# A change to a kernel

A Trainium2 kernel in raw Bass. Each change is traced through the code before it is run; then its result is given, and at the end why.

## The inputs

From the reference program:

~~~python
kernel_name = 'mk_gnn_resnorm_d4_gnn_r32_1f9c45'
~~~

The reference program's inputs, by name, type and shape:

~~~text
x: float32 [3125, 32]
src: int32 [53125]
dst: int32 [53125]
edge_attr_10: float32 [53125, 10]
edge_attr_3: float32 [53125, 3]
edge_attr_32: float32 [53125, 32]
edge_weight: float32 [53125]
L0_gnn_W1a: float32 [32, 128]
L0_gnn_b1a: float32 [128]
L0_gnn_W2a: float32 [128, 32]
L0_gnn_b2a: float32 [32]
L0_gnn_W1b: float32 [32, 128]
L0_gnn_b1b: float32 [128]
L0_gnn_W2b: float32 [128, 32]
L0_gnn_b2b: float32 [32]
L1_gnn_W1: float32 [10, 16]
L1_gnn_W2: float32 [16, 896]
L3_gnn_W_gat: float32 [32, 256]
L3_gnn_att_src: float32 [8, 32]
L3_gnn_att_dst: float32 [8, 32]
L3_gnn_bias_gat: float32 [32]
L3_gnn_w1: float32 [32, 128]
L3_gnn_b1: float32 [128]
L3_gnn_w2: float32 [128, 32]
L3_gnn_b2: float32 [32]
L3_gnn_g1: float32 [32]
L3_gnn_be1: float32 [32]
L3_gnn_g2: float32 [32]
L3_gnn_be2: float32 [32]
~~~

## The kernel

This version passes the check below. Parts that the changes do not touch are left out, as marked.

~~~python
from contextlib import ExitStack
import numpy as np
import concourse.bass as bass
from concourse import mybir
ALU = mybir.AluOpType
ACT = mybir.ActivationFunctionType
F32 = mybir.dt.float32
BF16 = mybir.dt.bfloat16
F16 = mybir.dt.float16
I32 = mybir.dt.int32
AX = mybir.AxisListType
N, E, D = 3125, 53125, 32
HID = 128
HEADS = 8
P = 128
TILES = 8
GROUP = P * TILES
# ... lines 18 to 21 left out
NB = -(-(N + 1 + P) // P)
NT = NB * P
# ... lines 24 to 26 left out
CH = 2
QUARTS, NARROW = 4, 32
assert NG % 2 == 0 and NB % CH == 0
MUL, MOUT, FEAT = 16, 8, 80
# ... lines 31 to 38 left out
        self.nc, self.ctx, self.ins = nc, ctx, ins
# ... lines 40 to 49 left out
    def sb(self, name, shape, dt=F32, ctx=None):
        return (ctx or self.ctx).enter_context(self.nc.sbuf_tensor(name, shape, dt))
    def ps(self, name, ctx, shape=(P, 512), dt=F32):
        return ctx.enter_context(self.nc.psum_tensor(name, list(shape), dt))
# ... lines 54 to 129 left out
def act_match_at(act, t, at, row, g, off, step):
    step(act.activation(off[:].rearrange("p u e -> p (u e)"), row[:], ACT.Square, bias=t.node_neg[:, bass.ds(g, 1)]))
    return act.activation(at[:].rearrange("p u e -> p e u"), off[:].rearrange("p u e -> p (u e)").rearrange(
        "p (e u) -> p e u", u=TILES), ACT.Relu, bias=1.0, scale=-1.0)
def act_match_of(act, t, of, g, off, step):
    for u in range(TILES):
        ins = act.activation(off[:, u, :], t.iota_f[:], ACT.Square,
                             bias=t.rel_neg[:, bass.ds(g, 1), u:u + 1].rearrange("p g u -> p (g u)"))
    step(ins)
    return act.activation(of[:], off[:], ACT.Relu, bias=1.0, scale=-1.0)
# ... lines 140 to 153 left out
def setup(k, t):
# ... lines 155 to 157 left out
    with ExitStack() as ctx:
# ... lines 159 to 161 left out
        loads = [
            (t.ident[:], ins["ident"]), (t.tri[:], ins["tri"]), (t.spill[:], ins["spill"]),
# ... lines 164 to 188 left out
def windows(k, t):
# ... lines 190 to 194 left out
    with ExitStack() as ctx:
# ... lines 196 to 207 left out
        part = k.sb("win_part", [P, 1], F32, ctx)
        block = ctx.enter_context(nc.Block())
        @block.sync
        def _(sp):
# ... lines 212 to 220 left out
            sp.dma_start(t.first[:], ins["first"]).then_inc(loaded, 16)
# ... lines 222 to 232 left out
        def _(dve):
# ... lines 234 to 252 left out
            step(dve, dve.tensor_copy(t.first16[:], t.first[:, 0:1]))
# ... lines 254 to 265 left out
            step(dve, dve.tensor_scalar(part[:], t.spill[:], -float(SPILL), None, ALU.add))
            step(dve, dve.tensor_scalar(t.node[:], lo, part[:, 0:1], None, ALU.add))
# ... lines 268 to 272 left out
def mlp(k, tag, xT_name, xT_ap, nets, prepare=None):
    nc = k.nc
    n = len(nets)
    loaded = k.sem(f"{tag}_loaded")
    hid_done, relu_done = k.sems(f"{tag}_hid", n), k.sems(f"{tag}_relu", n)
    out_done, add_done = k.sems(f"{tag}_out", n), k.sems(f"{tag}_add", n)
    with ExitStack() as ctx:
        w1 = [k.sb(f"{tag}_w1_{i}", [D, HID], F32, ctx) for i in range(n)]
# ... lines 281 to 290 stand in the diff
        def _(sp):
            if xT_ap is None:
                sp.dma_start(xT[:], k.ins[xT_name]).then_inc(loaded, 16)
            for i, (a, b, c, d, _) in enumerate(nets):
                sp.dma_start(w1[i][:], k.ins[a]).then_inc(loaded, 16)
                sp.dma_start(b1[i][:], k.ins[b].rearrange("(h o) -> h o", o=1)).then_inc(loaded, 16)
                sp.dma_start(w2[i][:], k.ins[c]).then_inc(loaded, 16)
                sp.dma_start(b2[i][:], k.ins[d].partition_broadcast(P)).then_inc(loaded, 16)
        @block.tensor
# ... lines 300 to 336 stand in the diff
        rest = k.sb("l0t_rest", [P, 2, NB, D], F32, ctx)
        block = ctx.enter_context(k.nc.Block())
        @block.sync
        def _(sp):
            sp.dma_start(rows_of(t.h2), h2[:]).then_inc(stored, 16)
# ... lines 342 to 347 left out
def l0_edges_general(k, t, ctx):
    nc, ins = k.nc, k.ins
    loaded, tick, sp_tick = k.sems("l0_loaded", 2), k.sem("l0_tick"), k.sem("l0_sp_tick")
    gathered, mul_done, mm_done = k.sems("l0_gathered", 4), k.sems("l0_mul", 4), k.sems("l0_mm", 4)
# ... lines 352 to 362 left out
    before = k.sb("l0_before", [P, TILES, P], F32, ctx)
# ... lines 364 to 368 left out
    ps = [k.ps(f"l0_ps{q}", ctx, (P, 2, QUAD, 2 * D)) for q in range(4)]
# ... lines 370 to 403 left out
        def add(s, q, u):
            b, c = q // 2, QUAD * (q % 2) + u
            pool.indirect_dma_start(
                out=table[s][:], out_offset=bass.IndirectOffsetOnAxis(ap=to[s][b][:, c:c + 1], axis=0),
                in_=rows[q][:, side[s], u, :], in_offset=None, compute_op=ALU.add).then_inc(added[s], 16)
# ... lines 409 to 440 left out
    def _(dve):
        for q in range(4):
            dve.sem_inc(mul_done[q], 1)
        with dve.Fori(0, NITER) as i:
            for b in range(2):
# ... lines 446 to 466 left out
                for half in range(2):
                    q, c = 2 * b + half, QUAD * half
# ... lines 469 to 474 left out
    def _(act):
# ... lines 476 to 479 left out
        with act.Fori(0, NITER) as i:
            for b in range(2):
# ... lines 482 to 485 left out
                for half in range(2):
                    q = 2 * b + half
                    act.wait_ge(mm_done[q], i + 2)
                    act.wait_ge(rows_free[q], i + 1)
                    act.copy(rows[q][:], ps[q][:]).then_inc(rows_ready[q], 1)
# ... lines 491 to 505 left out
def l0_edges_windows(k, t, ctx):
# ... lines 507 to 510 left out
    fetched, sig_done, mul_done, mm_done = k.sem("w0_fetched"), k.sem("w0_sig"), k.sem("w0_mul"), k.sem("w0_mm")
    part_done, rest_done, ranked = k.sems("w0_part", 3), k.sems("w0_rest", 2), k.sem("w0_ranked")
    hid_done, relu_done = k.sem("w0_hid"), k.sem("w0_relu")
# ... lines 514 to 521 left out
    assert BC * CHUNKS == BLOCKS
# ... lines 523 to 527 left out
    w1 = k.sb("w0_w1", [TILES * 10, TILES * MUL], F32, ctx)
# ... lines 529 to 542 left out
    p_fetch, p_src, p_dst, p_hid = (k.ps(f"w0_p_{name}", ctx) for name in ("fetch", "src", "dst", "hid"))
# ... lines 544 to 548 left out
    def _(sp):
# ... lines 550 to 562 left out
        for u in range(TILES):
            sp.dma_start(w1[u * 10:(u + 1) * 10, u * MUL:(u + 1) * MUL], ins["L1_W1"]).then_inc(wts, 16)
# ... lines 565 to 609 left out
    def _(dve):
        dve.memset(blank16[:], 0.0).then_inc(dve_step, 1)
        dve.memset(w1[:], 0.0).then_inc(dve_step, 1)
        def pick(b, c):
            for j in range(BC):
                ins_ = dve.tensor_scalar(oh[c][:, j, :], row_s[b][:], t.node_id[:, c * BC + j:c * BC + j + 1], None,
                                         ALU.is_equal)
            ins_.then_inc(oh_done, 1)
# ... lines 618 to 621 left out
        for c in range(CHUNKS):
            pick(0, c)
        match_at(0)
        with dve.Fori(0, NITER) as i:
            for b in range(2):
# ... lines 627 to 632 left out
                def ahead(c):
                    dve.wait_ge(oh_used, g * CHUNKS + (c + 1))
                    pick(1 - b, c)
# ... lines 636 to 654 left out
                step(dve.scalar_tensor_tensor(
                    out=away[:], in0=p_rank, scalar=t.first[:, 1:2],
# ... lines 657 to 661 left out
    def _(act):
        act.sem_inc(rows_free, 1)
        act.sem_inc(rows_ready, 1)
        act.sem_inc(relu_done, 1)
        def sigmoid(g, b, turn):
            act.wait_ge(loaded[b], turn * (16 * LOADS))
            act.activation(msg[b][:, :, D:2 * D], feat[b][:].rearrange("p (u d) -> p u d", d=D),
                           ACT.Sigmoid).then_inc(sig_done, 1)
        def squares(g, rows, neg):
            for u in range(TILES):
                ins_ = act.activation(off[:, u, :], rows(u), ACT.Square,
                                      bias=neg[:, bass.ds(g, 1), u:u + 1].rearrange("p g u -> p (g u)"))
            ins_.then_inc(act_step, 1)
        def match_eq(g, b):
            squares(g, lambda u: row_s[b][:, u * P:(u + 1) * P], t.src_neg)
            act.wait_ge(act_step, g * 2 + 1)
            act.activation(eq[b][:], off[:], ACT.Relu, bias=1.0, scale=-1.0).then_inc(eq_done, 1)
        def match_of(g, b):
            squares(g, lambda u: t.lanes16[:], t.rel_neg)
            act.wait_ge(act_step, g * 2 + 2)
            act.activation(of[b][:], off[:], ACT.Relu, bias=1.0, scale=-1.0).then_inc(of_done, 1)
# ... lines 683 to 686 left out
        with act.Fori(0, NITER) as i:
            for b in range(2):
# ... lines 689 to 691 left out
                act.copy(parts[b][:, 0], msg[b][:]).then_inc(part_done[0], 1)
                act.wait_ge(hid_done, g + 1)
                act.activation(t.hid[:, bass.ds(g * TILES, TILES), :],
                               p_hid[:, 0:TILES * MUL].rearrange("p (u c) -> p u c", c=MUL), ACT.Relu,
                               scale=HID_SCALE).then_inc(relu_done, 1)
                act.wait_ge(rest_done[0], g + 1)
                act.copy(parts[b][:, 1], rest[0][:]).then_inc(part_done[1], 1)
# ... lines 699 to 701 left out
                act.copy(parts[b][:, 2], rest[1][:]).then_inc(part_done[2], 1)
# ... lines 703 to 710 left out
                act.copy(rows_s[b][:], p_src[:].rearrange("p (u d) -> p u d", d=2 * D)).then_inc(rows_ready, 1)
    @block.tensor
    def _(pe):
# ... lines 714 to 738 left out
        def hidden(b, nth):
            pe.wait_ge(relu_done, nth)
            pe.matmul(p_hid[:, 0:TILES * MUL], emb[b][:], w1[:], start=True, stop=True).then_inc(hid_done, 1)
# ... lines 742 to 746 left out
        with pe.Fori(0, NITER) as i:
            for b in range(2):
# ... lines 749 to 766 left out
                pe.matmul(p_dst[:, 0:2 * D], t.ident[:], cur[b][:], start=False, stop=True).then_inc(mm_done, 1)
# ... lines 768 to 854 left out
def l1_edges_general(k, t, ctx):
# ... lines 856 to 859 left out
    turned, hid_done, turn_copied, relu_done = k.sem("l1_turned"), k.sem("l1_hid"), k.sem("l1_turn_copied"), k.sem("l1_relu")
    g_done, prod_done, sum_done = k.sem("l1_g"), k.sem("l1_prod"), k.sem("l1_sum")
    tanh_done, msg_done = k.sem("l1_tanh"), k.sem("l1_msg")
    mm_done, rows_ready, rows_free = k.sems("l1_mm", 4), k.sems("l1_rows", 4), k.sems("l1_rows_free", 4)
# ... lines 864 to 873 left out
    w1 = k.sb("l1_w1", [10, MUL], F32, ctx)
# ... lines 875 to 880 left out
    hid = [k.sb(f"l1_hid{i}", [P, QUAD, MUL], F32, ctx) for i in range(2)]
# ... lines 882 to 888 left out
    p_turn, p_hid, p_sum = (k.ps(f"l1_p{n}", ctx) for n in ("turn", "hid", "sum"))
# ... lines 890 to 896 left out
    def _(sp):
# ... lines 898 to 904 left out
        sp.dma_start(w1[:], ins["L1_W1"]).then_inc(wts, 16)
# ... lines 906 to 927 left out
        def add(q, u):
            b, c = q // 2, QUAD * (q % 2) + u
            pool.indirect_dma_start(
                out=t.l1_dst[:], out_offset=bass.IndirectOffsetOnAxis(ap=to[b][:, c:c + 1], axis=0),
                in_=rows[q][:, u, :], in_offset=None, compute_op=ALU.add).then_inc(added, 16)
# ... lines 933 to 958 left out
    def _(dve):
# ... lines 960 to 979 left out
        first = [0]
        def first_step(ins_):
            first[0] += 1
            ins_.then_inc(dve_step, 1)
            dve.wait_ge(dve_step, first[0])
        dots(0, 0, 0, 32 * QUAD, first_step)
        with dve.Fori(0, NITER) as i:
            for q in range(4):
                b, half, c = q // 2, q % 2, QUAD * (q % 2)
# ... lines 989 to 994 left out
                def multiply(u):
                    n = i * (4 * QUAD) + (q * QUAD + u)
                    dve.wait_ge(g_done, n + 1)
                    dve.tensor_tensor(prod[u][:], p_g[u % 2][:, :, 0:HALF].rearrange("p a (x c) -> p a x c", c=MUL),
                                      over(hid[q % 2][:, u, :].unsqueeze(1).unsqueeze(1), [P, 2, HALF // MUL, MUL]),
                                      ALU.mult).then_inc(prod_done, 1)
# ... lines 1001 to 1005 left out
                dve.wait_ge(relu_done, i * 4 + (q + 1))
# ... lines 1007 to 1038 left out
    def _(act):
# ... lines 1040 to 1051 left out
        def turn(nth, n):
            act.wait_ge(hid_done, n)
            act.activation(hid[nth % 2][:].rearrange("p t c -> p (t c)"), p_hid[:, 0:QUAD * MUL], ACT.Relu,
                           scale=HID_SCALE).then_inc(relu_done, 1)
            act.wait_ge(turned, n)
            act.copy(featT[nth % 2][0:FEAT], p_turn[0:FEAT, :]).then_inc(turn_copied, 1)
# ... lines 1058 to 1060 left out
        with act.Fori(0, NITER) as i:
            for q in range(4):
# ... lines 1063 to 1069 left out
                act.copy(rows[q][:], p_sum[:, 0:QUAD * D].rearrange("p (t d) -> p t d", d=D)).then_inc(rows_ready[q], 1)
    @block.tensor
    def _(pe):
# ... lines 1073 to 1075 left out
        def turn(q, nth, feat_turn):
            b, c = q // 2, q % 2
            for u in range(QUAD):
                mm = pe.matmul(p_hid[:, u * MUL:(u + 1) * MUL], emb[b][:, (c * QUAD + u) * P:(c * QUAD + u + 1) * P],
                               w1[:], start=True, stop=True)
            mm.then_inc(hid_done, 1)
            pe.wait_ge(dots_done[q], feat_turn)
            pe.wait_ge(comps_done[q], feat_turn)
            for u in range(QUAD):
                mm = pe.transpose(p_turn[0:FEAT, u * P:(u + 1) * P],
                                  feat[nth % 2][:, u].rearrange("p s f -> p (s f)"), t.ident[:])
            mm.then_inc(turned, 1)
# ... lines 1088 to 1119 left out
def l1_edges_windows(k, t, ctx):
# ... lines 1121 to 1125 left out
    turned, turn_copied, g_done, prod_done, sum_done = (
        k.sem("w1_turned"), k.sem("w1_turn_copied"), k.sem("w1_g"), k.sem("w1_prod"), k.sem("w1_sum"))
    act_step, pool_step = k.sem("w1_act"), k.sem("w1_pool")
    tanh_done, msg_done, mm_done, dve_step = k.sem("w1_tanh"), k.sem("w1_msg"), k.sem("w1_mm"), k.sem("w1_dve")
# ... lines 1130 to 1184 left out
    def _(pool):
# ... lines 1186 to 1190 left out
        def messages(i, q):
            g, c = i * 2 + q // 2, QUAD * (q % 2)
            turn = i * 4 + (q + 1)
# ... lines 1194 to 1196 left out
            pool.wait_ge(mm_done, turn)
# ... lines 1198 to 1202 left out
            pool.wait_ge(tanh_done, turn)
# ... lines 1204 to 1241 left out
    def _(dve):
# ... lines 1243 to 1264 left out
        def match_at(g, b, turn):
            dve.wait_ge(loaded[b], turn * (16 * LOADS))
            dve.tensor_scalar(at[b][:].rearrange("p u e -> p (u e)"), row[b][:], t.lane[:, 0:1], None,
                              ALU.is_equal).then_inc(at_done, 1)
        first = [0]
        def first_step(ins_):
            first[0] += 1
            ins_.then_inc(dve_step, 1)
            dve.wait_ge(dve_step, first[0])
        match_at(0, 0, 1)
        dots(0, 0, 0, 16 * QUAD, 1, first_step)
        with dve.Fori(0, NITER) as i:
            for q in range(4):
                b, half, c = q // 2, q % 2, QUAD * (q % 2)
# ... lines 1279 to 1284 left out
                def multiply(u):
                    n = i * (4 * QUAD) + (q * QUAD + u)
                    dve.wait_ge(g_done, n * 2 + 2)
                    dve.tensor_tensor(prod[u][:], p_g[u % 2][:, :, 0:HALF].rearrange("p a (x c) -> p a x c", c=MUL),
                                      over(t.hid[:, bass.ds(n, 1), :].unsqueeze(1), [P, 2, HALF // MUL, MUL]),
                                      ALU.mult).then_inc(prod_done, 1)
# ... lines 1291 to 1319 left out
    def _(act):
# ... lines 1321 to 1324 left out
        def place(q, nth):
            act.wait_ge(fetched, nth)
            act.copy(xg[q][:, :, 1, :], p_fetch[q % 2][:, 0:QUAD * D].rearrange("p (t d) -> p t d", d=D)).then_inc(placed, 1)
# ... lines 1328 to 1335 left out
        def turn(nth, n):
            act.wait_ge(turned, n)
            act.copy(featT[nth % 2][:], p_turn[:]).then_inc(turn_copied, 1)
        def match_of(g, b, half, n):
            for u in range(half * QUAD, half * QUAD + QUAD):
                ins_ = act.activation(off[:, u - half * QUAD, :], t.iota_f[:], ACT.Square,
                                      bias=t.rel_neg[:, bass.ds(g, 1), u:u + 1].rearrange("p g u -> p (g u)"))
# ... lines 1343 to 1359 left out
        with act.Fori(0, NITER) as i:
            for q in range(4):
# ... lines 1362 to 1372 left out
                if q % 2 == 1:
                    act.wait_ge(mm_done, i * 4 + (q + 3))
                    act.wait_ge(rows_free, i * 2 + (b + 1))
                    act.copy(rows[b][:], p_sum[:, b * D:(b + 1) * D]).then_inc(rows_ready, 1)
    @block.tensor
    def _(pe):
# ... lines 1379 to 1388 left out
        def turn(q, nth, feat_turn):
            pe.wait_ge(dots_done[q], feat_turn)
            pe.wait_ge(comps_done[q], feat_turn)
            for u in range(QUAD):
                mm = pe.transpose(p_turn[:, u * P:(u + 1) * P], feat[nth % 2][:, u], t.ident[:])
            mm.then_inc(turned, 1)
# ... lines 1395 to 1472 left out
def l2_edges_general(k, t, ctx):
    nc, ins = k.nc, k.ins
    loaded, tick, sp_tick = k.sems("l2_loaded", 2), k.sem("l2_tick"), k.sem("l2_sp_tick")
    gathered, mul_done, mm_done = k.sems("l2_gathered", 4), k.sems("l2_mul", 4), k.sems("l2_mm", 4)
# ... lines 1477 to 1479 left out
    W = D + 1
# ... lines 1481 to 1487 left out
    ps = [k.ps(f"l2_ps{q}", ctx) for q in range(4)]
# ... lines 1489 to 1548 left out
    def _(dve):
# ... lines 1550 to 1552 left out
        with dve.Fori(0, NITER) as i:
            for b in range(2):
# ... lines 1555 to 1561 left out
                for half in range(2):
                    q, c = 2 * b + half, QUAD * half
# ... lines 1564 to 1570 left out
    def _(act):
# ... lines 1572 to 1575 left out
        with act.Fori(0, NITER) as i:
            for q in range(4):
                act.wait_ge(mm_done[q], i + 2)
                act.wait_ge(rows_free[q], i + 1)
                act.copy(rows[q][:], ps[q][:, 0:QUAD * W].rearrange("p (u w) -> p u w", w=W)).then_inc(rows_ready[q], 1)
# ... lines 1581 to 1593 left out
def l2_edges_windows(k, t, ctx):
    nc = k.nc
    loaded, tick, sp_tick = k.sems("w2_loaded", 2), k.sem("w2_tick"), k.sem("w2_sp_tick")
    at_done, eq_done, fetched, mul_done, mm_done = (
        k.sem("w2_at"), k.sem("w2_eq"), k.sem("w2_fetched"), k.sem("w2_mul"), k.sem("w2_mm"))
# ... lines 1599 to 1604 left out
    W = D + 1
    PER_BANK = 5
    BANKS = BLOCKS // PER_BANK
    assert BANKS * PER_BANK == BLOCKS
# ... lines 1609 to 1710 left out
    def _(act):
        act.sem_inc(rows_ready, 1)
        act.sem_inc(rows_free, 1)
        with act.Fori(0, NITER) as i:
            for b in range(2):
# ... lines 1716 to 1718 left out
                act.copy(parts[b][:, :, 0, :], msg[b][:]).then_inc(part_done[0], 1)
                act.wait_ge(rest_done[0], g + 1)
                act.copy(parts[b][:, :, 1, :], rest[0][:]).then_inc(part_done[1], 1)
                act.wait_ge(rest_done[1], g + 1)
                act.copy(parts[b][:, :, 2, :], rest[1][:]).then_inc(part_done[2], 1)
                act.wait_ge(rows_free, g + 1)
                act.copy(to[b][:], t.to_src[:, bass.ds(g, 1), DENSE:TILES].rearrange("p g u -> p (g u)"))
                act.wait_ge(mm_done, g + 2)
                act.copy(rows[b][:], p_src[:, 0:TABLES * W].rearrange("p (u w) -> p u w", w=W)).then_inc(rows_ready, 1)
# ... lines 1728 to 1765 left out
def turn_nodes(k, tag, t, x, xT):
    nc = k.nc
    picked, turned, copied = k.sem(f"{tag}_picked"), k.sem(f"{tag}_turned"), k.sem(f"{tag}_copied")
    with ExitStack() as ctx:
        part = k.sb(f"{tag}_part", [P, CH, D], F32, ctx)
        ps = k.ps(f"{tag}_ps", ctx)
        block = ctx.enter_context(nc.Block())
        @block.vector
        def _(dve):
            with dve.Fori(0, NB // CH) as c:
                dve.wait_ge(turned, c + 1)
                dve.tensor_copy(part[:], x[:, bass.ds(c * CH, CH), :]).then_inc(picked, 1)
        @block.tensor
        def _(pe):
            pe.sem_inc(turned, 1)
            with pe.Fori(0, NB // CH) as c:
                pe.wait_ge(picked, c + 1)
                pe.wait_ge(copied, c + 1)
                for b in range(CH):
                    mm = pe.transpose(ps[0:D, b * P:(b + 1) * P], part[:, b, :], t.ident[:])
                mm.then_inc(turned, 1)
        @block.scalar
        def _(act):
            act.sem_inc(copied, 1)
            with act.Fori(0, NB // CH) as c:
                act.wait_ge(turned, c + 2)
                act.copy(xT[:, bass.ds(c * (CH * P), CH * P)], ps[0:D, 0:CH * P]).then_inc(copied, 1)
def l3_scores(k, t, xT, a_all):
    nc, ins = k.nc, k.ins
    picked = k.sem("l3s_picked")
    loaded, dve_step, mm_done, copied, stored, done = (
        k.sem("l3s_loaded"), k.sem("l3s_dve"), k.sem("l3s_mm"), k.sem("l3s_copied"), k.sem("l3s_stored"), k.sem("l3s_done"))
    with ExitStack() as ctx:
# ... lines 1799 to 1805 stand in the diff
        @block.sync
        def _(sp):
            sp.dma_start(wg[:], ins["L3_W_gat"].rearrange("d (h c) -> d h c", c=D)).then_inc(loaded, 16)
            for n, name in enumerate(("att_src", "att_dst")):
                sp.dma_start(att[:, n].rearrange("d h c -> d (h c)"),
                             ins[f"L3_{name}"].rearrange("h c -> (h c)").partition_broadcast(D)).then_inc(loaded, 16)
            sp.wait_ge(done, 1)
            sp.dma_start(rows_of(t.x3), x_a[:]).then_inc(stored, 16)
            sp.wait_ge(stored, 16)
        @block.vector
        def _(dve):
            step = chained(dve_step)
# ... lines 1818 to 1848 stand in the diff
    gathered, kept, spread = k.sems("l3m_gathered", 4), k.sems("l3m_kept", 4), k.sems("l3m_spread", 4)
    read, put = k.sem("l3m_read"), k.sems("l3m_put", QUAD)
    eq_done, diag_done, mm_done, red_done, new_done = (
        k.sems("l3m_eq", 2), k.sem("l3m_diag"), k.sem("l3m_mm"), k.sem("l3m_red"), k.sem("l3m_new"))
    consts, dve_step = k.sem("l3m_consts"), k.sem("l3m_step")
    LOADS = 3
    W = D + HEADS
# ... lines 1856 to 1866 left out
    ps = [k.ps(f"l3m_ps{n}", ctx, (P, HEADS, P)) for n in range(2)]
# ... lines 1868 to 1929 left out
    def _(dve):
# ... lines 1931 to 1933 left out
        step(dve, dve.tensor_scalar(low[:], t.ident[:], LOWEST, None, ALU.mult))
# ... lines 1935 to 1937 left out
        with dve.Fori(0, NITER) as i:
            for q in range(4):
# ... lines 1940 to 1948 left out
                def spread_out(u):
                    n = i * 16 + (q * QUAD + u)
                    dve.wait_ge(mm_done, n + 1)
                    ins_ = dve.tensor_tensor(diag[u % 2][:], over(t.ident[:].unsqueeze(1), [P, HEADS, P]),
# ... lines 1953 to 1970 left out
    def _(act):
        for q in range(4):
            act.sem_inc(kept[q], 1)
        with act.Fori(0, NITER) as i:
            for q in range(4):
                act.wait_ge(gathered[q], (i + 1) * (16 * QUAD))
                act.copy(t.x_edge[:, bass.ds(i * 16 + q * QUAD, QUAD), :], xg[q][:]).then_inc(kept[q], 1)
# ... lines 1978 to 1994 left out
def l3_max_windows(k, t, ctx):
# ... lines 1996 to 1998 left out
    neq_done, turned, copied, mm_done, red_done = (
# ... lines 2000 to 2003 left out
    W = D + HEADS
    PARTS = 3
    K = PARTS * HEADS
# ... lines 2007 to 2009 left out
    low, ident = k.sb("m_low", [P, P], BF16, ctx), k.sb("m_ident", [P, P], BF16, ctx)
    pick_f, pick = k.sb("m_pick_f", [K, HEADS], F32, ctx), k.sb("m_pick", [P, HEADS, P], BF16, ctx)
# ... lines 2012 to 2014 left out
    aT = [k.sb(f"m_aT{b}", [P, GROUP], BF16, ctx) for b in range(2)]
# ... lines 2016 to 2018 left out
    ps = [k.ps(f"m_ps{n}", ctx, (P, 2, 512)) for n in range(2)]
# ... lines 2020 to 2023 left out
    def _(sp):
# ... lines 2025 to 2027 left out
        sp.dma_start(pick_f[:], ins["pick"]).then_inc(filled, 16)
# ... lines 2029 to 2075 left out
    def _(dve):
# ... lines 2077 to 2079 left out
        step(dve, dve.tensor_scalar(low[:], t.ident[:], LOWEST, None, ALU.mult))
        step(dve, dve.tensor_copy(ident[:], t.ident[:]))
        step(dve, dve.memset(pick[:], 0.0))
        step(dve, dve.tensor_copy(pick[0:K], over(pick_f[:].unsqueeze(2), [K, HEADS, P])))
        for b in range(2):
            step(dve, dve.memset(aT[b][:], 0.0))
        STEPS = 4
        def prepare(g, b, turn, count):
# ... lines 2088 to 2091 left out
            a, pt = xg[b][:, :, D:W], parts[b]
            dve.wait_ge(gathered[b], turn * (16 * TILES))
            step(dve.tensor_copy(pt[:, :, 0, :], a))
            step(dve.tensor_tensor(rest[:, 0], a, pt[:, :, 0, :], ALU.subtract))
            step(dve.tensor_copy(pt[:, :, 1, :], rest[:, 0]))
            step(dve.tensor_tensor(rest[:, 1], rest[:, 0], pt[:, :, 1, :], ALU.subtract))
            dve.tensor_copy(pt[:, :, 2, :], rest[:, 1]).then_inc(split_done[b], 1)
# ... lines 2099 to 2112 left out
    def _(act):
        def differ(g, b, turn):
            act.wait_ge(loaded[b], turn * (16 * LOADS))
            act.activation(neq[b][:].rearrange("p u e -> p e u"), row[b][:].rearrange("p (e u) -> p e u", u=TILES),
                           ACT.Square, bias=t.node_neg[:, bass.ds(g, 1)]).then_inc(neq_done, 1)
        differ(0, 0, 1)
        act.wait_ge(consts, 6)
        act.wait_ge(turned, 1)
        act.copy(aT[0][0:K], p_turn[:]).then_inc(copied, 1)
        with act.Fori(0, NITER) as i:
            for b in range(2):
                g = i * 2 + b
                act.wait_ge(gathered[b], (i + 1) * (16 * TILES))
                act.copy(t.x_edge[:, bass.ds(g * TILES, TILES), :], xg[b][:]).then_inc(kept[b], 1)
                act.wait_ge(mm_done, g * HEADS + 1)
                differ(g + 1, 1 - b, i + (b + 1))
                act.wait_ge(turned, g + 2)
                act.copy(aT[1 - b][0:K], p_turn[:]).then_inc(copied, 1)
    @block.tensor
    def _(pe):
        pe.wait_ge(consts, 6)
        pe.sem_inc(red_done, 2)
        def turn(b, nth):
            pe.wait_ge(split_done[b], nth)
            for u in range(TILES):
                mm = pe.transpose(p_turn[:, u * P:(u + 1) * P], parts[b][:, u].rearrange("p a h -> p (a h)"), ident[:])
            mm.then_inc(turned, 1)
        turn(0, 1)
        with pe.Fori(0, NITER) as i:
            for b in range(2):
                g = i * 2 + b
                pe.wait_ge(copied, g + 1)
                pe.wait_ge(neq_done, g + 1)
                for h in range(HEADS):
                    if h == 5:
                        turn(1 - b, i + (b + 1))
                    pe.wait_ge(red_done, g * HEADS + (h + 1))
                    for half in range(2):
                        pe.matmul(ps[h % 2][:, half, :], pick[:, h, :], aT[b][:, half * 512:(half + 1) * 512],
                                  start=True, stop=False)
                        mm = pe.matmul(ps[h % 2][:, half, :], low[:],
                                       neq[b][:, half * 4:half * 4 + 4, :].rearrange("p u e -> p (u e)"),
# ... lines 2155 to 2157 left out
def l3_max_narrow(k, t, ctx):
# ... lines 2159 to 2161 left out
    neq_done, turned, copied, mm_done, red_done = (
# ... lines 2163 to 2167 left out
    W = D + HEADS
    PARTS = 3
    K = PARTS * HEADS
    PASSES = 2
    HP = HEADS // PASSES
    R = QUARTS * NARROW // HP
    assert HP * NARROW == P and GROUP // QUARTS == TILES * R
    idx = [k.sb(f"n_idx{b}", [P, TILES], I32, ctx) for b in range(2)]
    row = [k.sb(f"n_row{b}", [P, GROUP], F16, ctx) for b in range(2)]
    ident = k.sb("n_ident", [P, P], BF16, ctx)
    lane_neg = k.sb("n_lane_neg", [P, 1], F32, ctx)
    pick_f = k.sb("n_pick_f", [K, HEADS], F32, ctx)
    pick = k.sb("n_pick", [P, PASSES, HP, NARROW], BF16, ctx)
# ... lines 2181 to 2189 left out
    ps = [k.ps(f"n_ps{n}", ctx, (P, QUARTS, GROUP // QUARTS)) for n in range(PASSES)]
# ... lines 2191 to 2194 left out
    def _(sp):
# ... lines 2196 to 2201 left out
        sp.dma_start(pick_f[:], ins["pick"]).then_inc(filled, 16)
        for hp in range(HP):
            sp.dma_start(fold[hp * NARROW:(hp + 1) * NARROW], ins["ident"][0:NARROW, 0:NARROW]).then_inc(filled, 16)
# ... lines 2205 to 2236 left out
    def _(dve):
# ... lines 2238 to 2259 left out
        def prepare(b, turn, step):
            a, pt = xg[b][:, :, D:W], parts[b]
            dve.wait_ge(gathered[b], turn * (16 * TILES))
# ... lines 2263 to 2266 left out
            dve.tensor_copy(pt[:, :, 2, :], rest[:, 1]).then_inc(split_done[b], 1)
# ... lines 2268 to 2295 left out
    def _(act):
        def differ(b, turn):
            act.wait_ge(loaded[b], turn * (16 * LOADS))
            act.activation(mv[b][NARROW:2 * NARROW], row[b][NARROW:2 * NARROW], ACT.Square,
                           bias=lane_neg[NARROW:2 * NARROW, 0:1]).then_inc(neq_done, 1)
        act.wait_ge(consts, 5)
        differ(0, 1)
        act.wait_ge(turned, 1)
        act.copy(mv[0][0:K], p_turn[:]).then_inc(copied, 1)
        with act.Fori(0, NITER) as i:
            for b in range(2):
                g = i * 2 + b
                act.wait_ge(gathered[b], (i + 1) * (16 * TILES))
                act.copy(t.x_edge[:, bass.ds(g * TILES, TILES), :], xg[b][:]).then_inc(kept[b], 1)
                act.wait_ge(mm_done, g * PASSES)
                differ(1 - b, i + (b + 1))
                act.wait_ge(turned, g + 2)
                act.copy(mv[1 - b][0:K], p_turn[:]).then_inc(copied, 1)
    @block.tensor
    def _(pe):
        pe.wait_ge(consts, 11)
        def turn(b, nth):
            pe.wait_ge(split_done[b], nth)
            for u in range(TILES):
                mm = pe.transpose(p_turn[:, u * P:(u + 1) * P], parts[b][:, u].rearrange("p a h -> p (a h)"), ident[:])
            mm.then_inc(turned, 1)
        turn(0, 1)
        with pe.Fori(0, NITER) as i:
            for b in range(2):
                g = i * 2 + b
                pe.wait_ge(copied, g + 1)
                pe.wait_ge(neq_done, g + 1)
                edges = mv[b][0:2 * NARROW].rearrange("k (u q r) -> k q u r", u=TILES, q=QUARTS)
                for a in range(PASSES):
                    pe.wait_ge(red_done, g * PASSES)
                    for n in range(QUARTS):
                        mm = pe.matmul(ps[a][:, n, :], pick[0:2 * NARROW, a].rearrange("k h n -> k (h n)"), edges[:, n],
                                       start=True, stop=True)
                    mm.then_inc(mm_done, 1)
                turn(1 - b, i + (b + 1))
# ... lines 2336 to 2342 left out
        for j in range(NB):
            mm = pe.transpose(p_top[:, j * HEADS:(j + 1) * HEADS], top[:, j * P:(j + 1) * P], t.ident[0:HEADS, 0:HEADS])
# ... lines 2345 to 2388 left out
def l3_edges_general(k, t, ctx):
    nc, ins = k.nc, k.ins
    loaded, tick, sp_tick = k.sems("l3_loaded", 2), k.sem("l3_tick"), k.sem("l3_sp_tick")
    gathered, used, mm_done = k.sems("l3_gathered", 4), k.sems("l3_used", 4), k.sems("l3_mm", 4)
# ... lines 2393 to 2396 left out
    W = HEADS * D + HEADS
# ... lines 2398 to 2407 left out
    ps = [k.ps(f"l3_ps{n}", ctx, (P, QUAD, 512)) for n in range(2)]
# ... lines 2409 to 2497 left out
    def _(act):
# ... lines 2499 to 2502 left out
        with act.Fori(0, NITER) as i:
            for q in range(4):
# ... lines 2505 to 2509 left out
                act.copy(rows[q][:], ps[q % 2][:, :, 0:W]).then_inc(rows_ready[q], 1)
# ... lines 2511 to 2523 left out
def l3_edges_windows(k, t, ctx):
# ... lines 2525 to 2527 left out
    al_done, exp_done, msg_done, mm_done = k.sem("w3_al"), k.sem("w3_exp"), k.sem("w3_msg"), k.sem("w3_mm")
# ... lines 2529 to 2531 left out
    W = HEADS * D + HEADS
# ... lines 2533 to 2572 left out
    def _(dve):
# ... lines 2574 to 2577 left out
        def match_at(b, turn):
            dve.wait_ge(loaded[b], turn * (16 * LOADS))
# ... lines 2580 to 2608 left out
    def _(act):
# ... lines 2610 to 2614 left out
        def sums(g, b):
            act.wait_ge(mm_done, g + 2)
            act.wait_ge(rows_free, g + 1)
            act.copy(rows[b][:], p_sum[b][:, 0:W]).then_inc(rows_ready, 1)
# ... lines 2619 to 2627 left out
    def _(pe):
        pe.sem_inc(mm_done, 1)
        def fetch(b, nth):
            pe.wait_ge(at_done, nth)
            for u in range(TILES):
                for part in range(3):
                    mm = pe.matmul(p_dm[b][:, u * 2 * HEADS:(u + 1) * 2 * HEADS], at[b][:, u, :], win[b][:, part, :],
                                   start=(part == 0), stop=(part == 2))
# ... lines 2636 to 2649 left out
def l3_attend(k, t, h, self_w):
    nc, ins = k.nc, k.ins
    loaded, dve_step, norm_done = k.sem("l3a_loaded"), k.sem("l3a_dve"), k.sem("l3a_norm")
    picked, turned, copied, mm_done, out_done = (
        k.sem("l3a_picked"), k.sem("l3a_turned"), k.sem("l3a_copied"), k.sem("l3a_mm"), k.sem("l3a_out"))
    var_ready, std_ready = k.sem("l3a_var"), k.sem("l3a_std")
    HC = HEADS * D
    with ExitStack() as ctx:
# ... lines 2658 to 2668 stand in the diff
        def _(sp):
            sp.dma_start(a[0][:], rows_of(t.l3_dst)).then_inc(loaded, 16)
            for hd in range(HEADS):
                sp.dma_start(wg[D * (hd % 4):D * (hd % 4 + 1), hd // 4, :],
                             ins["L3_W_gat"][:, hd * D:(hd + 1) * D]).then_inc(loaded, 16)
# ... lines 2674 to 2676 left out
        def _(dve):
            step = chained(dve_step)
            dve.wait_ge(loaded, 16 * LOADS)
            den = a[0][:, :, HC:HC + HEADS]
# ... lines 2681 to 2684 left out
            step(dve, dve.tensor_tensor(a[0][:, :, 0:HC], a[0][:, :, 0:HC], a[1][:, :, 0:HC], ALU.add))
            step(dve, dve.tensor_scalar(den, den, 1e-16, None, ALU.add))
            step(dve, dve.reciprocal(den, den))
            step(dve, dve.tensor_scalar(den, den, 1.0 / HEADS, None, ALU.mult))
            for hd in range(HEADS):
# ... lines 2690 to 2701 stand in the diff
            step(dve, dve.tensor_tensor(h[:], h[:], over(vecs[:, 1:2, :], [P, NB, D]), ALU.mult))
# ... lines 2703 to 2731 stand in the diff
        k.sem("fin_loaded"), k.sem("fin_dve"), k.sem("fin_var"), k.sem("fin_std"), k.sem("fin_done"), k.sem("fin_stored"))
    with ExitStack() as ctx:
        vecs = k.sb("fin_vecs", [P, 2, D], F32, ctx)
        c, q, st = (k.sb("fin_c", [P, NB, D], F32, ctx), k.sb("fin_q", [P, NB, D], F32, ctx),
                    k.sb("fin_st", [P, 4, NB], F32, ctx))
# ... lines 2737 to 2761 left out
def l3(k, t, out):
# ... lines 2763 to 2767 left out
    with ExitStack() as ctx:
        self_w = k.sb("self_w", [P, NB, HEADS], F32, outer)
        t.x_edge = k.sb("x_edge", [P, NG * TILES, D + HEADS], F32, ctx)
        with ExitStack() as c0:
            a_all = k.sb("a_all", [P, NB, 2 * HEADS], F32, c0)
            t.l3_mx = k.sb("l3_mx", [P, NB, HEADS], F32, c0)
            with ExitStack() as c1:
                xT = k.sb("l3_xT", [D, NT], F32, c1)
                turn_nodes(k, "l3t", t, t.x, xT)
                l3_scores(k, t, xT, a_all)
# ... lines 2778 to 2782 left out
    with ExitStack() as ctx:
        h, ff = k.sb("l3_h", [P, NB, D], F32, ctx), k.sb("l3_ff", [P, NB, D], F32, ctx)
        l3_attend(k, t, h, self_w)
        xT = k.sb("l3_hT", [D, NT], F32, ctx)
        turn_nodes(k, "l3u", t, h, xT)
        mlp(k, "l3f", None, xT, [("L3_w1", "L3_b1", "L3_w2", "L3_b2", ff)])
# ... lines 2789 to 2791 left out
def program(nc, ins, out, upto=99):
    with ExitStack() as ctx:
        k = Kit(nc, ctx, ins)
        t = Tables()
        t.ident, t.tri = k.sb("ident", [P, P]), k.sb("tri", [P, P])
# ... lines 2797 to 2820 left out
        t.first, t.first16 = k.sb("first", [P, 2]), k.sb("first16", [P, 1], BF16)
# ... lines 2822 to 2826 left out
        t.hid = k.sb("hid", [P, NG * TILES, MUL], F32, hid_ctx)
        with ExitStack() as c0:
            t.h1, h2 = k.sb("h1", [P, NB, D], F32, c0), k.sb("h2", [P, NB, D], F32, c0)
            mlp(k, "l0m", "xT", None, [("L0_W1a", "L0_b1a", "L0_W2a", "L0_b2a", t.h1),
# ... lines 2831 to 2866 left out
def layouts(inputs):
# ... lines 2868 to 2875 left out
    first = np.stack([2.0 ** order, 2.0 ** np.maximum(order + 1.0, -126.0)], axis=1).astype(np.float32)
# ... lines 2877 to 2880 left out
    out = {
        "src_row": rows_by_tile(padded(a("src"), el, N)), "dst_row": rows_by_tile(padded(a("dst"), el, N)),
        "x_rows": x, "xT": np.ascontiguousarray(x.T),
# ... lines 2884 to 2887 left out
        "iota": np.arange(P, dtype=np.int32), "pick": np.tile(np.eye(HEADS, dtype=np.float32), (3, 1)),
        "ident": np.eye(P, dtype=np.float32), "tri": np.tril(np.ones((P, P), np.float32), -1),
# ... lines 2890 to 2894 left out
        "first": first,
# ... lines 2896 to 2901 left out
    for name in ("W_gat", "att_src", "att_dst", "bias_gat", "w1", "b1", "w2", "b2", "g1", "be1", "g2", "be2"):
# ... lines 2903 to 2914 left out
~~~

## The check

Each version is built for the chip and then run in the instruction-level simulator with its race detector on. The run must end, and the outputs must be finite and agree with the reference within bounds. A version can fail by a data race, a semaphore race, a deadlock, NaN or inf, wrong values, a read of memory that it has not written, or a refusal by the build. The simulator fills memory that was never written with NaN and refuses most reads of bytes that still belong to an earlier tile. The race detector takes semaphore waits and drains, with what follows from them, as order. Queue order serves between TensorE's matmuls and transposes, except in the row-tile case below; on another engine it does not order a compute instruction's write after an earlier compute instruction's read, whatever the distance. It also counts as data races, when nothing orders them, two engines on one PSUM bank and 32-partition quadrant, reads included; two matmuls from different row tiles of one tiling mode into one bank and quadrant; and two Pool instructions in which different Q7 cores both read or both write the same 16 partitions, the cores being counted from each operand's start partition. A wait on an engine's compute instruction covers its earlier compute instructions. Most reads of SBUF or PSUM bytes last written under another tensor's name are refused, padding included.

## Change 1, to the kernel above

~~~diff
--- before.py
+++ after.py
@@ -281,10 +281,12 @@
         b1 = [k.sb(f"{tag}_b1_{i}", [HID, 1], F32, ctx) for i in range(n)]
         w2 = [k.sb(f"{tag}_w2_{i}", [HID, D], F32, ctx) for i in range(n)]
         b2 = [k.sb(f"{tag}_b2_{i}", [P, D], F32, ctx) for i in range(n)]
-        hid = [k.sb(f"{tag}_h{i}", [HID, CH * P], F32, ctx) for i in range(n)]
+        hid = [[k.sb(f"{tag}_h{i}_{h}", [HID, CH * P], F32, ctx) for h in range(2)] for i in range(n)]
         ph = [k.ps(f"{tag}_ph{i}", ctx) for i in range(n)]
         po = [k.ps(f"{tag}_po{i}", ctx) for i in range(n)]
         block = ctx.enter_context(nc.Block())
+        LAST = NB // CH - 1
+        assert LAST % 2 == 0
         n_loads = 4 * n + (xT_ap is None)
         xT = k.sb(f"{tag}_xT", [D, NT], F32, ctx) if xT_ap is None else xT_ap
         @block.sync
@@ -300,37 +302,57 @@
         def _(pe):
             pe.wait_ge(loaded, 16 * n_loads)
             for i in range(n):
-                pe.sem_inc(out_done[i], 1)
-            with pe.Fori(0, NB // CH) as c:
+                pe.sem_inc(out_done[i], 2)
+            def hidden(c, h, first):
                 for i in range(n):
-                    pe.matmul(ph[i][:, 0:CH * P], w1[i][:], xT[:, bass.ds(c * (CH * P), CH * P)],
+                    if not first:
+                        pe.wait_ge(relu_done[i], c)
+                    pe.matmul(ph[i][:, h * CH * P:(h + 1) * CH * P], w1[i][:], xT[:, bass.ds(c * (CH * P), CH * P)],
                               start=True, stop=True).then_inc(hid_done[i], 1)
+            def output(c, h):
                 for i in range(n):
-                    pe.wait_ge(relu_done[i], c + 1)
+                    pe.wait_ge(relu_done[i], c + 2)
                     pe.wait_ge(add_done[i], c + 1)
                     for b in range(CH):
-                        mm = pe.matmul(po[i][:, b * D:(b + 1) * D], hid[i][:, b * P:(b + 1) * P], w2[i][:],
-                                       start=True, stop=True)
+                        mm = pe.matmul(po[i][:, (h * CH + b) * D:(h * CH + b + 1) * D], hid[i][h][:, b * P:(b + 1) * P],
+                                       w2[i][:], start=True, stop=True)
                     mm.then_inc(out_done[i], 1)
+            hidden(0, 0, True)
+            with pe.Fori(0, LAST // 2) as r:
+                for h in range(2):
+                    hidden(r * 2 + (h + 1), 1 - h, False)
+                    output(r * 2 + h, h)
+            output(LAST, 0)
         @block.scalar
         def _(act):
             act.wait_ge(loaded, 16 * n_loads)
-            with act.Fori(0, NB // CH) as c:
+            for i in range(n):
+                act.sem_inc(relu_done[i], 1)
+            def relu(c, h):
                 for i in range(n):
                     act.wait_ge(hid_done[i], c + 1)
                     act.wait_ge(out_done[i], c + 1)
-                    act.activation(hid[i][:], ph[i][:, 0:CH * P], ACT.Relu, bias=b1[i][:, 0:1]).then_inc(relu_done[i], 1)
+                    act.activation(hid[i][h][:], ph[i][:, h * CH * P:(h + 1) * CH * P], ACT.Relu,
+                                   bias=b1[i][:, 0:1]).then_inc(relu_done[i], 1)
+            with act.Fori(0, LAST // 2) as r:
+                for h in range(2):
+                    relu(r * 2 + h, h)
+            relu(LAST, 0)
         @block.vector
         def _(dve):
             dve.wait_ge(loaded, 16 * n_loads)
             for i in range(n):
-                dve.sem_inc(add_done[i], 1)
-            with dve.Fori(0, NB // CH) as c:
+                dve.sem_inc(add_done[i], 2)
+            def add(c, h):
                 for i in range(n):
-                    dve.wait_ge(out_done[i], c + 2)
+                    dve.wait_ge(out_done[i], c + 3)
                     dve.tensor_tensor(nets[i][4][:, bass.ds(c * CH, CH), :],
-                                      po[i][:, 0:CH * D].rearrange("p (b d) -> p b d", d=D),
+                                      po[i][:, h * CH * D:(h + 1) * CH * D].rearrange("p (b d) -> p b d", d=D),
                                       over(b2[i][:].unsqueeze(1), [P, CH, D]), ALU.add).then_inc(add_done[i], 1)
+            with dve.Fori(0, LAST // 2) as r:
+                for h in range(2):
+                    add(r * 2 + h, h)
+            add(LAST, 0)
 def l0_tables(k, t, h2):
     split, stored = k.sem("l0t_split"), k.sem("l0t_stored")
     with ExitStack() as ctx:
@@ -1799,7 +1821,9 @@
         wg = k.sb("l3s_wg", [D, HEADS, D], F32, ctx)
         att = k.sb("l3s_att", [D, 2, HEADS, D], F32, ctx)
         va = k.sb("l3s_va", [D, 2, HEADS], F32, ctx)
-        part = k.sb("l3s_part", [D, CH * P], F32, ctx)
+        part = [k.sb(f"l3s_part{h}", [D, CH * P], F32, ctx) for h in range(2)]
+        LAST = NB // CH - 1
+        assert LAST % 2 == 0
         x_a = k.sb("l3s_x_a", [P, NB, D + HEADS], F32, ctx)
         ps = k.ps("l3s_ps", ctx)
         block = ctx.enter_context(nc.Block())
@@ -1818,31 +1842,43 @@
             dve.wait_ge(loaded, 48)
             step(dve, dve.tensor_tensor(att[:], att[:], over(wg[:].unsqueeze(1), [D, 2, HEADS, D]), ALU.mult))
             step(dve, dve.tensor_reduce(va[:], att[:], AX.X, ALU.add))
-            dve.sem_inc(copied, 1)
-            with dve.Fori(0, NB // CH) as c:
-                dve.wait_ge(mm_done, c + 2)
+            dve.sem_inc(copied, 2)
+            def store(c, h):
+                dve.wait_ge(mm_done, c + 3)
                 dve.tensor_copy(a_all[:, bass.ds(c * CH, CH), :],
-                                ps[:, 0:CH * 16].rearrange("p (b a) -> p b a", b=CH)).then_inc(copied, 1)
-            dve.wait_ge(copied, NB // CH + 1)
+                                ps[:, h * CH * 16:(h + 1) * CH * 16].rearrange("p (b a) -> p b a", b=CH)).then_inc(copied, 1)
+            with dve.Fori(0, LAST // 2) as r:
+                for h in range(2):
+                    store(r * 2 + h, h)
+            store(LAST, 0)
+            dve.wait_ge(copied, LAST + 3)
             step(dve, dve.tensor_copy(x_a[:, :, 0:D], t.x[:]))
             step(dve, dve.tensor_copy(x_a[:, :, D:D + HEADS], a_all[:, :, 0:HEADS]))
             dve.sem_inc(done, 1)
         @block.scalar
         def _(act):
-            act.sem_inc(mm_done, 1)
-            with act.Fori(0, NB // CH) as c:
+            act.sem_inc(mm_done, 2)
+            def pick(c, h):
                 act.wait_ge(mm_done, c + 1)
-                act.copy(part[:], xT[:, bass.ds(c * (CH * P), CH * P)]).then_inc(picked, 1)
+                act.copy(part[h][:], xT[:, bass.ds(c * (CH * P), CH * P)]).then_inc(picked, 1)
+            with act.Fori(0, LAST // 2) as r:
+                for h in range(2):
+                    pick(r * 2 + h, h)
+            pick(LAST, 0)
         @block.tensor
         def _(pe):
             pe.wait_ge(dve_step, 2)
-            with pe.Fori(0, NB // CH) as c:
+            def score(c, h):
                 pe.wait_ge(copied, c + 1)
                 pe.wait_ge(picked, c + 1)
                 for b in range(CH):
-                    mm = pe.matmul(ps[:, b * 16:(b + 1) * 16], part[:, b * P:(b + 1) * P],
+                    mm = pe.matmul(ps[:, (h * CH + b) * 16:(h * CH + b + 1) * 16], part[h][:, b * P:(b + 1) * P],
                                    va[:].rearrange("d s h -> d (s h)"), start=True, stop=True)
                 mm.then_inc(mm_done, 1)
+            with pe.Fori(0, LAST // 2) as r:
+                for h in range(2):
+                    score(r * 2 + h, h)
+            score(LAST, 0)
 def l3_max_general(k, t, ctx):
     nc, ins = k.nc, k.ins
     loaded, tick, sp_tick = k.sems("l3m_loaded", 2), k.sem("l3m_tick"), k.sem("l3m_sp_tick")
@@ -2658,11 +2694,13 @@
         a = [k.sb(f"l3a_s{n}", [P, NB, HC + HEADS], F32, ctx) for n in range(2)]
         wg = k.sb("l3a_wg", [P, 2, D], F32, ctx)
         vecs = k.sb("l3a_vecs", [P, 3, D], F32, ctx)
-        part = k.sb("l3a_part", [P, CH, HC], F32, ctx)
-        aT = k.sb("l3a_aT", [P, CH * 2, P], F32, ctx)
+        part = [k.sb(f"l3a_part{h}", [P, CH, HC], F32, ctx) for h in range(2)]
+        aT = [k.sb(f"l3a_aT{h}", [P, CH * 2, P], F32, ctx) for h in range(2)]
         c, q, st = (k.sb("l3a_c", [P, NB, D], F32, ctx), k.sb("l3a_q", [P, NB, D], F32, ctx),
                     k.sb("l3a_st", [P, 4, NB], F32, ctx))
-        pt, po = k.ps("l3a_pt", ctx, (P, CH * 2, P)), k.ps("l3a_po", ctx)
+        pt, po = [k.ps(f"l3a_pt{h}", ctx, (P, CH * 2, P)) for h in range(2)], k.ps("l3a_po", ctx)
+        LAST = NB // CH - 1
+        assert LAST % 2 == 0
         block = ctx.enter_context(nc.Block())
         LOADS = 1 + HEADS + 3
         @block.sync
@@ -2690,12 +2728,16 @@
                 step(dve, dve.tensor_tensor(a[1][:, :, hd * D:(hd + 1) * D], a[0][:, :, hd * D:(hd + 1) * D],
                                             over(a[0][:, :, HC + hd:HC + hd + 1], [P, NB, D]), ALU.mult))
             dve.sem_inc(norm_done, 1)
-            dve.sem_inc(out_done, 1)
-            with dve.Fori(0, NB // CH) as n:
-                dve.wait_ge(mm_done, n + 2)
+            dve.sem_inc(out_done, 2)
+            def store(n, o):
+                dve.wait_ge(mm_done, n + 3)
                 dve.tensor_copy(h[:, bass.ds(n * CH, CH), :],
-                                po[:, 0:CH * D].rearrange("p (b d) -> p b d", b=CH)).then_inc(out_done, 1)
-            dve.wait_ge(out_done, NB // CH + 1)
+                                po[:, o * CH * D:(o + 1) * CH * D].rearrange("p (b d) -> p b d", b=CH)).then_inc(out_done, 1)
+            with dve.Fori(0, LAST // 2) as r:
+                for o in range(2):
+                    store(r * 2 + o, o)
+            store(LAST, 0)
+            dve.wait_ge(out_done, LAST + 3)
             step(dve, dve.tensor_tensor(h[:], h[:], over(vecs[:, 0:1, :], [P, NB, D]), ALU.add))
             step(dve, dve.tensor_tensor(h[:], h[:], t.x[:], ALU.add))
             layer_norm(dve, step, h[:], h[:], c[:], q[:], st, var_ready, std_ready, 1)
@@ -2703,29 +2745,47 @@
             step(dve, dve.tensor_tensor(h[:], h[:], over(vecs[:, 2:3, :], [P, NB, D]), ALU.add))
         @block.scalar
         def _(act):
+            act.sem_inc(copied, 1)
             act.wait_ge(norm_done, 1)
-            with act.Fori(0, NB // CH) as n:
+            def pick(n, o):
+                act.copy(part[o][:], a[1][:, bass.ds(n * CH, CH), 0:HC]).then_inc(picked, 1)
+            def turn_copy(n, o):
+                act.wait_ge(turned, n + 2)
                 act.wait_ge(mm_done, n + 1)
-                act.copy(part[:], a[1][:, bass.ds(n * CH, CH), 0:HC]).then_inc(picked, 1)
-                act.wait_ge(turned, n + 1)
-                act.copy(aT[:], pt[:]).then_inc(copied, 1)
+                act.copy(aT[o][:], pt[o][:]).then_inc(copied, 1)
+            pick(0, 0)
+            with act.Fori(0, LAST // 2) as r:
+                for o in range(2):
+                    act.wait_ge(turned, r * 2 + (o + 1))
+                    pick(r * 2 + (o + 1), 1 - o)
+                    turn_copy(r * 2 + o, o)
+            turn_copy(LAST, 0)
             std_of(act, st, var_ready, std_ready, 1)
         @block.tensor
         def _(pe):
-            pe.sem_inc(mm_done, 1)
-            with pe.Fori(0, NB // CH) as n:
+            pe.sem_inc(mm_done, 2)
+            pe.sem_inc(turned, 1)
+            def turn(n, o):
                 pe.wait_ge(picked, n + 1)
                 for b in range(CH):
                     for half in range(2):
-                        mm = pe.transpose(pt[:, 2 * b + half, :], part[:, b, half * P:(half + 1) * P], t.ident[:])
+                        mm = pe.transpose(pt[o][:, 2 * b + half, :], part[o][:, b, half * P:(half + 1) * P], t.ident[:])
                 mm.then_inc(turned, 1)
-                pe.wait_ge(copied, n + 1)
+            def multiply(n, o):
+                pe.wait_ge(copied, n + 2)
                 pe.wait_ge(out_done, n + 1)
                 for b in range(CH):
                     for half in range(2):
-                        mm = pe.matmul(po[:, b * D:(b + 1) * D], aT[:, 2 * b + half, :], wg[:, half, :],
-                                       start=(half == 0), stop=(half == 1))
+                        mm = pe.matmul(po[:, (o * CH + b) * D:(o * CH + b + 1) * D], aT[o][:, 2 * b + half, :],
+                                       wg[:, half, :], start=(half == 0), stop=(half == 1))
                 mm.then_inc(mm_done, 1)
+            turn(0, 0)
+            with pe.Fori(0, LAST // 2) as r:
+                for o in range(2):
+                    pe.wait_ge(copied, r * 2 + (o + 1))
+                    turn(r * 2 + (o + 1), 1 - o)
+                    multiply(r * 2 + o, o)
+            multiply(LAST, 0)
 def finish(k, t, h, ff, out):
     nc, ins = k.nc, k.ins
     loaded, dve_step, var_ready, std_ready, done, stored = (
~~~

### Trace

**Step 1. The hunks in order.**
- `mlp`, buffers: `hid` becomes two [HID, 256] tiles per net. `LAST = NB // CH - 1` and an assert are added.
- `mlp`, tensor: `hidden` and `output` are software pipelined. `ph[i]` and `po[i]` are each used in two column halves, and `out_done` is seeded with 2.
- `mlp`, scalar: `relu_done` is seeded with 1. The relu reads half `h` of `ph[i]` and writes `hid[i][h]`.
- `mlp`, vector: `add_done` is seeded with 2, `out_done` is waited at c + 3, and half `h` of `po[i]` is read.
- `l3_scores`: two `part` tiles, two halves of `ps`, and seeds of 2 on `copied` and `mm_done`.
- `l3_attend`: two `part`, two `aT`, two `pt` tensors, two halves of one `po`. Seeds are `out_done` 2, `mm_done` 2, `copied` 1, `turned` 1.

**Step 2. Trip counts.** NB = ceil((3125 + 1 + 128) / 128) = ceil(3254 / 128) = 26. NB // CH = 13, so LAST = 12, which is even, and the assert holds. `Fori(0, 6)` with two halves covers 0 to 11, and the tail does 12 with half 0. In the PE loop `hidden` runs 1 to 12 after the prologue's 0, and its last call is `hidden(12, 0)`, at r = 5, h = 1. Every chunk is done once, and h equals the chunk's parity throughout. Columns reach 13 * 256 = 3328 = NT.

**Step 3. Sizes.** `ph[i]` comes from `k.ps`, default shape (P, 512) in F32, which is 2048 bytes per partition, exactly one PSUM bank. Half 0 is columns 0 to 255 and half 1 is columns 256 to 511, so both lie in the same bank. For `po[i]`, half 0 is columns 0 to 63 and half 1 is 64 to 127, again one bank. No matmul output crosses a bank. `hid` grows by 1 KiB per net, which is small.

**Step 4. Can PE write `ph` while ACT still needs that half?** `relu_done[i]` starts at 1, and after relu(k) it is k + 2. `hidden(c)` runs `pe.wait_ge(relu_done[i], c)`, which guarantees relu(c - 2). The half of chunk c was last read by relu(c - 2). For c = 1 the wait is for 1, met by the seed, and half 1 has no earlier reader. For c = 7 it is 7 = relu(5). For c = 12 it is 12 = relu(10). No bytes are overwritten early.

**Step 5. Does the same wait keep the bank to one engine?** relu(c - 1) is not covered by `hidden(c)`'s wait. First trip: PE issues `hidden(0, 0, True)`, and hid_done becomes 1. ACT's `act.wait_ge(hid_done[i], 1)` passes, `out_done` ≥ 1 is met by the seed of 2, and the activation reads `ph[i]` columns 0:256 on 128 partitions. Meanwhile PE's `hidden(1, 1, False)` waits relu_done ≥ 1, met by ACT's `sem_inc`, and writes `ph[i]` columns 256:512 on the same 128 partitions. Bank and all four quadrants coincide.

**Step 6. Is there any other edge between them?** relu(0) waits for hid_done 1, which is hidden(0) only, and nothing makes it wait for hidden(1). PE waits for nothing that relu(0) produces before hidden(1). The `loaded` waits come earlier on both. The first PE wait that covers relu(0) is in `output(0, 0)`, `relu_done ≥ 2`, after hidden(1) in program order. So the pair is unordered. In the middle, hidden(7) needs relu(5) while relu(6) needs only hidden(6) and output(4), so the pair hidden(7) and relu(6) is open too. At the end hidden(12) and relu(11) are the same. The Trainium skill's page on PSUM says that a TensorE write and a ScalarE read in one bank and quadrant at once collide even at disjoint columns, and the check counts it as a data race.

**Step 7. `po` in `mlp`.** add_done is k + 3 after add(k). `output(c)` waits `add_done[i] ≥ c + 1`, which is add(c - 2). add(c - 1) waits out_done ≥ c + 2, given by output(c - 1), and reads the other half. output(1) writes columns 64:128 while add(0) may read 0:64: a second conflict, between PE and DVE.

**Step 8. `hid` in SBUF.** relu(c) waits out_done ≥ c + 1. Output(k) leaves k + 3, so output(c - 2) is done, the last reader of `hid[i][h]`. output(c) waits relu_done ≥ c + 2, which is relu(c). Both directions close by those lines.

**Step 9. `l3_scores`.** pick(c) waits mm_done ≥ c + 1, which is score(c - 2), covering `part[h]`. score(c) waits picked ≥ c + 1, which is pick(c). The final `copied` is 2 + 13 = 15 = LAST + 3, so the drain is exact. But score(c) waits copied ≥ c + 1, only store(c - 2), while store(c - 1) reads the other half of the single bank `ps`: score(1) against store(0) is open again.

**Step 10. `l3_attend`, SBUF and `pt`.** pick(n + 1) waits turned ≥ n + 1; turn(k) leaves k + 2, so turn(n - 1), the last reader of `part[1 - o]`, is done. turn(n + 1) waits copied ≥ n + 1, which is turn_copy(n - 1), and the two `pt` tensors fill a bank each (4 * 128 * 4 = 2048 bytes), so PE and ACT stay on different banks. turn_copy(n) waits mm_done ≥ n + 1, which is multiply(n - 2), for `aT[o]`. These all hold.

**Step 11. `l3_attend`, `po`.** multiply(n) waits out_done ≥ n + 1, which is store(n - 2), while store(n - 1) reads the other half in one bank. multiply(1) against store(0) is a further conflict. The two accumulation groups are consecutive in PE order, so `start` clearing the bank's bits harms no open sum.

**Step 12. Deadlock and semaphores.** Each wait in `mlp` is met on the first trip: hidden(1) by the seed, relu(0) by hidden(0), output(0) by relu(0) and the seed of 2, add(0) at 3 by output(0). Each seed sits ahead of its own engine's later increments on that semaphore, so a value has one source. No cycle appears, and the values would be right in the order of the half-buffers.

**Step 13. Weighing.** The build should accept the shapes, and the pipeline should progress. What is met first is in the first `mlp`: hidden(1) writes the bank of `ph[i]` while relu(0) reads it, with nothing ordering the two on any schedule. The same fault recurs in three further places. The forecast is a data race, a PSUM bank conflict.

Verdict before the run: it fails with a data race (chance of passing: 3 in 100).

### Result

The version failed with a data race.

~~~text
PsumBankConflict: PSUM bank conflict (core 0): Activation READ(l0m_ph0) and the earlier PE WRITE(l0m_ph0) both use PSUM bank 0, partitions 0-31, and nothing orders them: the earlier instruction is PE instruction #3 and engine Activation is only synchronized with PE instructions through #1.
Prior Instruction I-233 :  PE Matmult out=[dt.float32@l0m_ph0_set+256:[[512, 128], [1, 256]]] in=[dt.float32@l0m_xT_set:R[PE_tmp_231][[3328, 32], [1, 256]], dt.float32@l0m_w1_0_set:[[128, 32], [1, 128]]] start_tensor_calc=True stop_tensor_calc=True tile_size=(32, 128) tile_position=(0, 0)  update:S[l0m_hid0]++1
Current Instruction I-292 : ACT Activation wait:S[l0m_out0]>=R[Activation_tmp_288] out=[dt.float32@l0m_h0_0_set:[[256, 128], [1, 256]]] in=[dt.float32@l0m_ph0_set:[[512, 128], [1, 256]], dt.float32@l0m_b1_0_set:[[1, 128], [1, 1]], 1, 0] func=ActivationFunctionType.Relu  update:S[l0m_relu0]++1
~~~

## Trying a fix

Steps 5 and 6 already found it: the PE write `I-233` at offset 256 of `l0m_ph0` is hidden(1), PE instruction #3, while `I-292` is relu(0), ordered only through #1. Each half needs its own bank. Steps 7, 9 and 11 name the same slip in both `po` and in `ps`.

~~~diff
--- before.py
+++ after.py
@@ -283,6 +283,6 @@
         b2 = [k.sb(f"{tag}_b2_{i}", [P, D], F32, ctx) for i in range(n)]
         hid = [[k.sb(f"{tag}_h{i}_{h}", [HID, CH * P], F32, ctx) for h in range(2)] for i in range(n)]
-        ph = [k.ps(f"{tag}_ph{i}", ctx) for i in range(n)]
-        po = [k.ps(f"{tag}_po{i}", ctx) for i in range(n)]
+        ph = [[k.ps(f"{tag}_ph{i}_{h}", ctx) for h in range(2)] for i in range(n)]
+        po = [[k.ps(f"{tag}_po{i}_{h}", ctx) for h in range(2)] for i in range(n)]
         block = ctx.enter_context(nc.Block())
         LAST = NB // CH - 1
@@ -308,5 +308,5 @@
                     if not first:
                         pe.wait_ge(relu_done[i], c)
-                    pe.matmul(ph[i][:, h * CH * P:(h + 1) * CH * P], w1[i][:], xT[:, bass.ds(c * (CH * P), CH * P)],
+                    pe.matmul(ph[i][h][:, 0:CH * P], w1[i][:], xT[:, bass.ds(c * (CH * P), CH * P)],
                               start=True, stop=True).then_inc(hid_done[i], 1)
             def output(c, h):
@@ -315,5 +315,5 @@
                     pe.wait_ge(add_done[i], c + 1)
                     for b in range(CH):
-                        mm = pe.matmul(po[i][:, (h * CH + b) * D:(h * CH + b + 1) * D], hid[i][h][:, b * P:(b + 1) * P],
+                        mm = pe.matmul(po[i][h][:, b * D:(b + 1) * D], hid[i][h][:, b * P:(b + 1) * P],
                                        w2[i][:], start=True, stop=True)
                     mm.then_inc(out_done[i], 1)
@@ -333,5 +333,5 @@
                     act.wait_ge(hid_done[i], c + 1)
                     act.wait_ge(out_done[i], c + 1)
-                    act.activation(hid[i][h][:], ph[i][:, h * CH * P:(h + 1) * CH * P], ACT.Relu,
+                    act.activation(hid[i][h][:], ph[i][h][:, 0:CH * P], ACT.Relu,
                                    bias=b1[i][:, 0:1]).then_inc(relu_done[i], 1)
             with act.Fori(0, LAST // 2) as r:
@@ -348,5 +348,5 @@
                     dve.wait_ge(out_done[i], c + 3)
                     dve.tensor_tensor(nets[i][4][:, bass.ds(c * CH, CH), :],
-                                      po[i][:, h * CH * D:(h + 1) * CH * D].rearrange("p (b d) -> p b d", d=D),
+                                      po[i][h][:, 0:CH * D].rearrange("p (b d) -> p b d", d=D),
                                       over(b2[i][:].unsqueeze(1), [P, CH, D]), ALU.add).then_inc(add_done[i], 1)
             with dve.Fori(0, LAST // 2) as r:
@@ -1826,5 +1826,5 @@
         assert LAST % 2 == 0
         x_a = k.sb("l3s_x_a", [P, NB, D + HEADS], F32, ctx)
-        ps = k.ps("l3s_ps", ctx)
+        ps = [k.ps(f"l3s_ps{h}", ctx) for h in range(2)]
         block = ctx.enter_context(nc.Block())
         @block.sync
@@ -1847,5 +1847,5 @@
                 dve.wait_ge(mm_done, c + 3)
                 dve.tensor_copy(a_all[:, bass.ds(c * CH, CH), :],
-                                ps[:, h * CH * 16:(h + 1) * CH * 16].rearrange("p (b a) -> p b a", b=CH)).then_inc(copied, 1)
+                                ps[h][:, 0:CH * 16].rearrange("p (b a) -> p b a", b=CH)).then_inc(copied, 1)
             with dve.Fori(0, LAST // 2) as r:
                 for h in range(2):
@@ -1873,5 +1873,5 @@
                 pe.wait_ge(picked, c + 1)
                 for b in range(CH):
-                    mm = pe.matmul(ps[:, (h * CH + b) * 16:(h * CH + b + 1) * 16], part[h][:, b * P:(b + 1) * P],
+                    mm = pe.matmul(ps[h][:, b * 16:(b + 1) * 16], part[h][:, b * P:(b + 1) * P],
                                    va[:].rearrange("d s h -> d (s h)"), start=True, stop=True)
                 mm.then_inc(mm_done, 1)
@@ -2699,5 +2699,6 @@
         c, q, st = (k.sb("l3a_c", [P, NB, D], F32, ctx), k.sb("l3a_q", [P, NB, D], F32, ctx),
                     k.sb("l3a_st", [P, 4, NB], F32, ctx))
-        pt, po = [k.ps(f"l3a_pt{h}", ctx, (P, CH * 2, P)) for h in range(2)], k.ps("l3a_po", ctx)
+        pt = [k.ps(f"l3a_pt{h}", ctx, (P, CH * 2, P)) for h in range(2)]
+        po = [k.ps(f"l3a_po{h}", ctx) for h in range(2)]
         LAST = NB // CH - 1
         assert LAST % 2 == 0
@@ -2733,5 +2734,5 @@
                 dve.wait_ge(mm_done, n + 3)
                 dve.tensor_copy(h[:, bass.ds(n * CH, CH), :],
-                                po[:, o * CH * D:(o + 1) * CH * D].rearrange("p (b d) -> p b d", b=CH)).then_inc(out_done, 1)
+                                po[o][:, 0:CH * D].rearrange("p (b d) -> p b d", b=CH)).then_inc(out_done, 1)
             with dve.Fori(0, LAST // 2) as r:
                 for o in range(2):
@@ -2777,5 +2778,5 @@
                 for b in range(CH):
                     for half in range(2):
-                        mm = pe.matmul(po[:, (o * CH + b) * D:(o * CH + b + 1) * D], aT[o][:, 2 * b + half, :],
+                        mm = pe.matmul(po[o][:, b * D:(b + 1) * D], aT[o][:, 2 * b + half, :],
                                        wg[:, half, :], start=(half == 0), stop=(half == 1))
                 mm.then_inc(mm_done, 1)
~~~

Each half now fills its own bank, and the existing waits cover the last reader two chunks back. No semaphore count changes. The risk is space: `l0m` very likely has two nets, so `ph` and `po` take all eight banks, while `l3_scores` takes two and `l3_attend` four. A third net, or another PSUM tensor still held there, would make the build refuse. `l3_edges_general` also fills eight banks, which speaks against one held throughout. Chance of passing: 90 in 100.

The patched version passed the check.

The pass confirms that a bank per half removes the reported pair's conflict, and that the banks fit; the two-net count was a guess at left-out lines. No run tested the `po` and `ps` edits alone. It cures the fault and gives up no overlap or part of the change, only PSUM: two more banks per net in `mlp`, one more each in `l3_scores` and `l3_attend`. The patched version was not run on a chip.

## Why change 1 failed

The rule comes from the check and the message: two engines on one PSUM bank and 32-partition quadrant need an order, even at disjoint columns. Before the change, `hidden` for chunk c + 1 came after the output matmuls, whose wait `pe.wait_ge(relu_done[i], c + 1)` covered relu(c).

A chip would be exposed too: the PSUM page reports TensorE writes colliding with ScalarE reads at disjoint columns, with `PSUM_COLLISION` and mostly wrong read data. It needs real overlap in time; this kernel was not run on a chip.

The trace in hindsight. The forecast was right, by the real cause. Steps 5 and 6 decided it, naming the pair that the check reported.

Step 12 is false if read beyond `mlp`. It says "Each seed sits ahead of its own engine's later increments"; in `l3_scores` the seed is `act.sem_inc(mm_done, 2)` while PE increments `mm_done`. The order still holds, since `score` waits for `picked`, which ACT raises after the seed.

The further conflicts of steps 7, 9 and 11 are absent from the patched version, which gives each half its own tensor. The message names none of them, so none was shown by a run alone. That pass also agrees with the SBUF and `pt` closures of steps 8, 9 and 10.

To carry over. When a PSUM tensor is double-buffered by columns and the waits are loosened to two chunks, check whether both halves share a bank and quadrant; if they do, the other engine's access to the neighbouring half needs an order as well.
